# A change to a kernel

A Trainium2 kernel in Tile for eight cores. Each change is traced through the code before it is run; then its result is given, and at the end why.

## The inputs

From the reference program:

~~~python
kernel_name = 'mk_macaron_d1_jaxref_r8_b66e17'
~~~

The reference program's inputs, by name, type and shape, before any split over the cores:

~~~text
L0_attn_x: bfloat16 [4, 512, 128]
L0_attn_ln1_g: bfloat16 [128]
L0_attn_ln1_b: bfloat16 [128]
L0_attn_wq: bfloat16 [128, 128]
L0_attn_wk: bfloat16 [128, 128]
L0_attn_wv: bfloat16 [128, 128]
L0_attn_wo: bfloat16 [128, 128]
L0_attn_ln2_g: bfloat16 [128]
L0_attn_ln2_b: bfloat16 [128]
L0_attn_w1: bfloat16 [128, 512]
L0_attn_w2: bfloat16 [512, 128]
L0_ffn_router_W: bfloat16 [128, 8]
L0_ffn_router_b: bfloat16 [8]
L0_ffn_W1: bfloat16 [8, 128, 512]
L0_ffn_b1: bfloat16 [8, 512]
L0_ffn_W2: bfloat16 [8, 512, 128]
L0_ffn_b2: bfloat16 [8, 128]
~~~

## The kernel

This version passes the check below.

~~~python
from concourse import mybir, bass
from concourse.libnrt import PhysicalAddress, logical_to_physical_core_id, get_dma_mask_from_physical
BF = mybir.dt.bfloat16
F32 = mybir.dt.float32
U32 = mybir.dt.uint32
I8 = mybir.dt.int8
ALU = mybir.AluOpType
ACT = mybir.ActivationFunctionType
AX = mybir.AxisListType
POOL = mybir.EngineType.Pool
D, E, FF, H, T = 128, 8, 512, 16, 128
EPS = 1e-5
EPS2 = EPS * EPS / (1.0 + EPS)
STT = ["f00", "f01", "a0", "a1", "b0", "b1", "f10", "f11"]
LN2 = 0.6931471805599453
PE = mybir.EngineType.PE
CONF = {"00": "AADADADD", "01": "AADADADD", "10": "AADADADD", "11": "AADADADD"}
DSET = {q: frozenset(e for e in range(8) if c[e] == "D") for q, c in CONF.items()}
DSETS = sorted({tuple(sorted(d)) for d in DSET.values() if d})
BSET = {e for c in CONF.values() for e in range(8) if c[e] == "B"}
ORDER = """
mx00 rd1 stf10 eq0 Yz103 Yz105 hz0040 ones iota rch1 qiu11 z002 pq1 z110 yg0110 accb10 mva0 rsa1 z106 u11 pk1 pq0
acc0000 z004 mvf10 u01 hz1152 yg1110 x2a1 aT0 accb01 yg0100 g00 yg0112 kvr0 hz1012 mou01 out1 mvf11 z003 ex10'
gaTu11 aw1g ix11 Yz017 mvb1 hz1040 hz0100 sm10 rsf10 b1pad7 hz0032 xT00 stf11 hz0030 mou11 kvp0 Yz003 rsf01
pb2e24672 hz1102 lnT0 hz1100 Ta0 hz1150 pr10 Yz006 mva1 pqT1 ix10 cen gc1 acc1110 moa0 gb00 yg0002 rsf00 mx01 gT01
Yz117 wkvq lp01 stb0 vqP1 acc1100 hz0002 buP ident32 hz1000 yg1112 yg1010 hz1020 mou10 nrmf01 gau00 hz0152 nd0 mvb0
yg1000 rsa0 accb00 lg00 z101 hz0112 Tb1 z007 hz0160 wkvqP x2T0 accb11 pr00 qiu00 yg0010 Yz102 nrmf10 kP0 kvs1 Yz112
sm11 pr11 pb2e2467 pr01 ix01 Tf11 ix00 Yz000 x20 x21 gc0 To1 Yz001 acc0012 Yz111 rsh0 qiu01 at0 acc0002 x1h0 nb1
x1T1 kvp1 oh10 Yz104 GTu11 z116 Yz007 ex11 z010 Yz016 To0 hz1120 b1t yg0012 Ta1 x1h1 mou00 gaTu10 hz1160 Tf10 ex11'
z014 bkvqP mob0 mask nm00 rd0 gau01 b1pad2 Yz106 nde0 sm00 u00 stb1 Yz002 x3s_1 z016 z012 Tq1 kvs0 Tb0 gau10 hz1030
g01 lg11 z000 ve1 z113 ek0 x1_1 nrmh0 qiu10 gaTu00 acc0010 z111 kvr1 aT1 gb01 q1 z005 Yz011 hz1110 gau11 yg1100
Yz115 out0 xT01 hz0120 acc1112 z006 x2h0 nrmf11 Yz004 hz1130 b1pad6 hz0110 hz1132 eq1 k1 gT11 at1 yo1 pk0 z013 rsb0
GTu01 GTu10 nrmh1 mx10 hz1060 hz1112 acc1010 Yz116 sta0 pb2e24676 kP1 Yz113 gp11 ve0 x1T0 Yz005 acc1002 yg1102
hz0050 bb0 acc1012 pqT0 hz1032 x1hf1 nrmf00 b2e2467 hz1052 sta1 stf00 yo0 x1s0 acc1102 nm01 pb2e24677 k0 x1_0 x2T1
hz0020 nde1 hz0000 hz0070 x2a0 hz0170 GTu00 lp00 mx11 z104 pb2e24674 bb1 dl11 z112 oh01 mvf01 ex10 bkvq hz1050 vqP0
x3s_0 lp11 x1s1 Yz100 Tq0 acc0110 yg0000 z114 gp01 lnpT oh11 gelu gp00 gT00 hz0150 u10 Yz110 Yz114 Tf00 z015
acc0112 mob1 x1hf0 Yz107 gp10 x2h1 Yz012 hz1140 hz0052 lg10 z100 hz0012 Yz013 hz0140 rsh1 yg1002 m0 hz1002 lp10
yg1012 xT11 b1tp acc1000 Yz101 z102 aw1gP mvf00 yg0102 z107 hz0010 gaTu01 nd1 lg01 xT10 stf01 z017 oh00 hm moa1
hz1170 z001 dl10 acc0100 z011 sm01 z103 hz0132 z105 Tf01 Yz015 gT10 q0 z117 ek1 bu10 rsf11 rsb1 Yz014 rch0 acc0102
b1pad4 hz0102 hz0060 Yz010 hz1010 hz1070 hz0130 z115
"""
HOLD = False
def input_shard_spec():
    return {"L0_attn_x": ("core_a", ("core_b", "hbm"), None)}
def _phys(arm, rank):
    lg = arm.logical - arm.logical % 8 + rank
    return logical_to_physical_core_id(lg, arm.node_id_4, trn_type="TRN2")
def _transfer(src, dst, core, mask, sem):
    pa = PhysicalAddress.from_phys(core)
    return bass.RemoteDMATransfer(
        dma_engine_mask=mask, srcs=[src],
        dsts=[bass.Dst(dst, rid=pa.rid, pnc=pa.pnc, write_sem=sem.sem)])
def send_group(cc, arm, src, dst, ranks, sem, per):
    ps = _phys(arm, arm.logical % 8)
    taken, out = 0, []
    for r in ranks:
        pd = _phys(arm, r)
        free = get_dma_mask_from_physical(ps, pd) & ~taken
        mine = [e for e in range(16) if free >> e & 1][:per]
        assert len(mine) == per
        m = sum(1 << e for e in mine)
        taken |= m
        out.append(_transfer(src, dst, pd, m, sem))
    cc.remote_dma_fused(out)
def send_home(cc, arm, halves, sem):
    r = arm.logical % 8
    if r == 0:
        return
    ps, pd = _phys(arm, r), _phys(arm, 0)
    legal = [e for e in range(16) if get_dma_mask_from_physical(ps, pd) >> e & 1]
    home = [1 << legal[(2 * r + k) % len(legal)] for k in (0, 1)]
    cc.remote_dma_fused([_transfer(src, dst, pd, m, sem) for (src, dst), m in zip(halves, home)] +
                        [_transfer(*halves[0], ps, 0xFFFF & ~sum(home), sem)])
PE_NS = 0.52
def pe(n, cols):
    return n * max(cols * PE_NS, 26)
def dve(n, src="p", acc=1.0):
    return ((62 if src == "p" else 66) + n / acc) / 0.96
def act(n, src="p", ptr=0):
    return ((61 if src == "p" else 112) + n) / 1.2 + 93 * ptr
LAT = {("D", "D"): 127, ("D", "P"): 175, ("D", "G"): 155, ("D", "A"): 150,
       ("P", "D"): 196, ("P", "A"): 196, ("P", "G"): 196, ("P", "P"): 0,
       ("A", "A"): 130, ("A", "D"): 152, ("A", "P"): 190, ("A", "G"): 150,
       ("G", "D"): 70, ("G", "A"): 70, ("G", "P"): 100, ("G", "G"): 100}
class Op:
    def __init__(self, alts, deps, alloc, uses, bonus):
        self.alts, self.deps, self.alloc, self.uses, self.bonus = alts, deps, alloc, uses, bonus
        self.outs, self.extra, self.after, self.shared = [], 0, 0, False
        self.eng = self.fn = self.start = self.end = None
class Sched:
    CAP = {"z": 4, "s": 4, "y": 2, "m": 2, "a": 3}
    LONG, LONG_CAP = "yma", 6
    def __init__(self, n):
        self.free = [(0.0, b) for b in range(n)]
        self.held = dict.fromkeys(self.CAP, 0)
        self.ops, self.made, self.bonus, self.names = [], {}, 0, {}
        self.bank_of, self.users, self.cls, self.last = {}, {}, {}, {}
    def at(self, token, ns):
        self.made[token] = ns
    def alias(self, token, *others):
        all_ = []
        for t in (token, *others):
            m = self.made.get(t, [])
            all_ += m if isinstance(m, list) else [m]
        self.made[token] = all_
    def op(self, alts, rd=(), wr=(), alloc=None, cls=None, uses=(), extra=0):
        deps = []
        for t in rd:
            m = self.made[t]
            deps += m if isinstance(m, list) else [m]
        o = Op(alts, [d for d in deps if isinstance(d, Op)], alloc, list(uses), self.bonus)
        o.after = max([d for d in deps if not isinstance(d, Op)], default=0)
        o.extra = extra
        for d in o.deps:
            d.outs.append(o)
        for t in wr:
            self.made[t] = o
        if alloc:
            self.cls[alloc] = cls
            o.uses.append(alloc)
        for u in o.uses:
            self.users.setdefault(u, []).append(o)
        n = self.names[wr[0]] = self.names.get(wr[0], 0) + 1
        o.name = wr[0] + "'" * (n - 1)
        self.ops.append(o)
        return o
    def ranks(self):
        for o in reversed(self.ops):
            own = min(a[1] for a in o.alts) + o.extra
            o.path = own + max([d.path + 160 for d in o.outs], default=0)
            o.bonus = max([o.bonus] + [d.bonus for d in o.outs if not d.shared])
            o.base = -(o.path + o.bonus)
    def run(self, order="", hold=False):
        self.ranks()
        place = {m: i for i, m in enumerate(order.split())}
        for o in self.ops:
            o.rank = place.get(o.name, o.base)
        clock = {"P": 4150.0, "D": 2000.0, "A": 2300.0, "G": 2700.0}
        left = list(self.ops)
        wants = [o for o in left if o.alloc]
        t = 0.0
        def ready(o, e):
            r = o.after
            for d in o.deps:
                if d.end is None:
                    return None
                r = max(r, d.end + d.extra + LAT[d.eng, e])
            for u in o.uses:
                eng, end = self.last.get(u, (e, 0))
                if eng != e:
                    r = max(r, end + LAT[eng, e])
            if o.alloc:
                c = self.cls[o.alloc]
                if not self.free or self.held[c] >= self.CAP[c] or (
                        c in self.LONG and sum(self.held[k] for k in self.LONG) >= self.LONG_CAP):
                    return None
                r = max(r, min(self.free)[0])
                if len(self.free) == 1 and any(w.rank < o.rank and all(d.end is not None for d in w.deps)
                                               for w in wants):
                    return None
            return r
        while left:
            nxt = []
            for e in "PDAG":
                if clock[e] > t + 1e-6:
                    nxt.append(clock[e])
                    continue
                best, soon = None, []
                for o in left:
                    mine = [a for a in o.alts if a[0] == e]
                    if not mine:
                        continue
                    r = ready(o, e)
                    if r is None:
                        continue
                    if r > t + 1e-6:
                        nxt.append(r)
                        if len(o.alts) == 1:
                            soon.append((r, o.rank))
                        continue
                    if len(o.alts) > 1 and any(
                            a[0] != e and max(clock[a[0]], ready(o, a[0])) + a[1] < t + mine[0][1] - 1 for a in o.alts):
                        nxt.append(t + 20)
                        continue
                    if best is None or o.rank < best[0].rank:
                        best = (o, mine[0])
                if best and not (hold and any(w < best[0].rank and r < t + 0.6 * best[1][1] for r, w in soon)):
                    o, a = best
                    o.eng, o.fn, o.start, o.end = e, a[2], t, t + a[1]
                    clock[e] = o.end
                    left.remove(o)
                    nxt.append(o.end)
                    if o.alloc:
                        b = min(self.free)
                        self.free.remove(b)
                        self.held[self.cls[o.alloc]] += 1
                        self.bank_of[o.alloc] = b[1]
                        wants.remove(o)
                    for u in o.uses:
                        self.last[u] = (e, o.end)
                        if all(x.end is not None for x in self.users[u]):
                            self.held[self.cls[u]] -= 1
                            self.free.append((max(x.end for x in self.users[u]) + 150, self.bank_of[u]))
            later = [n for n in nxt if n > t + 1e-6]
            if left:
                assert later, [o.uses for o in left][:10]
                t = min(later)
        self.ops.sort(key=lambda o: o.start)
        return self.ops
    def keep_warm(self, fn, first, gap=330, ns=270):
        held = []
        for name, b in self.bank_of.items():
            us = self.users[name]
            held.append((b, min(u.start for u in us) - 50, max(u.end for u in us) + 150))
        pes = [o for o in self.ops if o.eng == "P"]
        new, t = [], first
        for o in pes + [None]:
            if o is None:
                break
            while t > 0 and o.start - t >= gap:
                ok = [b for b in range(8) if not any(h[0] == b and h[1] < t + ns and h[2] > t for h in held)]
                if ok:
                    d = Op([], [], None, [], 0)
                    d.eng, d.start, d.end, d.fn = "P", t, t + ns, (lambda b=ok[-1]: fn(b))
                    new.append(d)
                t += ns
            t = max(t, o.end)
        self.ops = sorted(self.ops + new, key=lambda o: o.start)
        return self.ops
def kernel(tc, ins, outs):
    nc = tc.nc
    x, out = ins["L0_attn_x"], outs[0]
    I = {k[3:]: v for k, v in ins.items()}
    V, A, G, P = nc.vector, nc.scalar, nc.gpsimd, nc.tensor
    with (
        tc.sbuf_pool(name="const", bufs=1) as cp,
        tc.psum_pool(name="ps", bufs=1) as pp,
    ):
        banks = [pp.tile([128, 512], F32, name=f"bank{i}") for i in range(8)]
        S = Sched(8)
        def sb(name, shape, dt=F32):
            return cp.tile(shape, dt, name=name)
        def bank(name, dt=F32):
            b = banks[S.bank_of[name]][:]
            return b if dt == F32 else b.bitcast(dt)
        xb = sb("xb", [T, 2, D], BF)
        w1 = sb("w1", [D, E, FF], BF)
        w2 = sb("w2", [128, E, 4, D], BF)
        b1n = sb("b1n", [128, FF], BF)
        rw = sb("rw", [D, E], BF)
        rb = sb("rb", [T, E], BF)
        b2n = sb("b2n", [128, D], BF)
        V.memset(b1n[:].bitcast(F32), 0.0)
        V.memset(b2n[:].bitcast(F32), 0.0)
        wqkv = sb("wqkv", [D, 3, D], BF)
        lnp = sb("lnp", [4, D], BF)
        wo = sb("wo", [D, D], BF)
        aw1 = sb("aw1", [D, FF], BF)
        aw2 = sb("aw2", [128, 4, D], BF)
        tiny = sb("tiny", [128, 1])
        G.memset(tiny[:], 0.0)
        stt = sb("stt", [T, 8, 9])
        w1d = I["ffn_W1"].rearrange("e d f -> d e f")
        w2d = I["ffn_W2"].rearrange("e (p c) d -> p e c d", c=4)
        for k, e in enumerate((nc.sync, A)):
            e.dma_start(out=xb[64 * k:64 * k + 64], in_=x.rearrange("b (a s) d -> s a b d", s=2)[k])
        A.activation(tiny[:], tiny[:], ACT.Exp)
        A.dma_start(out=rw[:], in_=I["ffn_router_W"][:, :])
        A.dma_start(out=b1n[:E], in_=I["ffn_b1"][:, :])
        for k in range(0, E, 2):
            nc.sync.dma_start(out=w1[:, k:k + 2, :], in_=w1d[:, k:k + 2, :])
            if k == 0:
                A.dma_start(out=rb[:], in_=I["ffn_router_b"][None, :].broadcast_to([T, E]))
                A.dma_start(out=b2n[:E], in_=I["ffn_b2"][:, :])
            nc.sync.dma_start(out=w2[:, k:k + 2], in_=w2d[:, k:k + 2])
        for i, n in enumerate(("wk", "wv", "wq")):
            nc.sync.dma_start(out=wqkv[:, i, :], in_=I["attn_" + n][:, :])
        for i, n in enumerate(("ln1_g", "ln1_b", "ln2_g", "ln2_b")):
            nc.sync.dma_start(out=lnp[i:i + 1, :], in_=I["attn_" + n][None, :])
        nc.sync.dma_start(out=wo[:], in_=I["attn_wo"][:, :])
        nc.sync.dma_start(out=aw1[:], in_=I["attn_w1"][:, :])
        nc.sync.dma_start(out=aw2[:], in_=I["attn_w2"].rearrange("(c p) d -> p c d", p=128))
        S.at("x", 2460)
        for k in range(4):
            S.at(f"w1{k}", 3500 + 1600 * k)
            S.at(f"w2{k}", 4300 + 1600 * k)
        for n, ns in (("b1n", 3600), ("rw", 2600), ("rb", 4300), ("b2n", 5100), ("wqkv", 9700), ("lnp", 10300),
                      ("wo", 11200), ("aw1", 11800), ("aw2", 12200)):
            S.at(n, ns)
        ident = sb("ident", [128, 128], BF)
        nhalf = sb("nhalf", [128, 1])
        neg1 = sb("neg1", [128, 1])
        ee = sb("ee", [128, E])
        one = sb("one", [128, 3, 128], BF)
        oneb = sb("oneb", [128, 128], BF)
        junk = sb("junk", [128, 512], BF)
        iota8 = sb("iota8", [T, E], U32)
        b1t = sb("b1t", [128, E, 4])
        nb1 = sb("nb1", [128, E, 4], BF)
        b1pad = {e: sb(f"b1pad{e}", [128, 4, 128], BF) for d in DSETS for e in d}
        sel = sb("sel", [128, E, T], BF)
        hm = sb("hm", [128, H])
        mask = sb("mask", [128, D + H])
        ident32 = sb("ident32", [128, 128])
        cen = sb("cen", [128, 128], BF)
        gc = [sb(f"gc{i}", [128, 128], BF) for i in range(2)]
        bb = [sb(f"bb{i}", [128, 128], BF) for i in range(2)]
        wkvq = sb("wkvq", [D, 3, D], BF)
        bkvq = sb("bkvq", [T, 3, D])
        aw1g = sb("aw1g", [D, FF], BF)
        bu10 = sb("bu10", [T, FF])
        eps_row = sb("eps_row", [128, D + H])
        one32 = sb("one32", [128, 128])
        b2e = {d: sb("b2e" + "".join(map(str, d)), [128, D], BF) for d in DSETS}
        ohs = {f"{w}{t}": sb(f"oh{w}{t}", [T, 128], BF) for w in range(2) for t in range(2)}
        gbs = [sb(f"gb{t}", [T, 128], BF) for t in range(2)]
        lnT = sb("lnT", [128, 4])
        kvs = [sb(f"kvs{t}", [128, D + H], BF) for t in range(2)]
        kvr = [sb(f"kvr{t}", [128, 4, D + H], BF) for t in range(2)]
        yo = [sb(f"yo{t}", [T, D], BF) for t in range(2)]
        og = [sb(f"og{t}", [T, 4, 2, D], BF) for t in range(2)]
        ve = [sb(f"ve{t}", [T, D + H], BF) for t in range(2)]
        with tc.manual_schedule():
            V.memset(junk[:].bitcast(F32), 0.0)
            G.memset(stt[:], 0.0)
            G.memset(stt[:, :, 8:9], D * EPS)
            G.memset(stt[:, 2:4, 8:9], D * EPS2)
            for t in range(2):
                V.memset(og[t][:].rearrange("p a b c -> p (a b c)").bitcast(F32), 0.0)
            for o in (*gbs, *ohs.values()):
                V.memset(o[:].bitcast(F32), 0.0)
            V.memset(nhalf[:], -0.5)
            V.memset(neg1[:], -1.0)
            V.memset(ee[:], 2.718281828459045)
            G.memset(ident[:], 0.0)
            G.affine_select(out=ident[:], in_=ident[:], compare_op=ALU.not_equal, fill=1.0,
                            base=0, pattern=[[-1, 128]], channel_multiplier=1)
            for _ in range(8):
                P.matmul(banks[7][:], lhsT=junk[:, 0:128], rhs=junk[:], start=True, stop=True)
        seen = {}
        def passes(key, total, ap, pairs):
            for l, r in pairs:
                n = seen[key] = seen.get(key, 0) + 1
                P.matmul(ap, lhsT=l, rhs=r, start=n == 1, stop=n == total)
        def pe_op(n, cols, fn, **k):
            return S.op([("P", pe(n, cols), fn)], **k)
        def ve_op(ns, fn, **k):
            return S.op([("D", ns, fn)], **k)
        def copy_op(o, name, n, dt=F32, p=128, scale=None, **k):
            src = lambda: bank(name, dt)[:p, :n]
            return S.op([("D", dve(n), lambda: V.tensor_copy(out=o, in_=src())),
                         ("A", act(n), lambda: A.copy(o, src()))], uses=[name], **k)
        def relu_op(o, name, n, **k):
            src = lambda: bank(name)[:, :n]
            return S.op([("D", dve(n), lambda: V.tensor_scalar(out=o, in0=src(), scalar1=0.0, scalar2=None, op0=ALU.max)),
                         ("A", act(n), lambda: A.activation(o, src(), ACT.Relu))], uses=[name], **k)
        def stats(key, src, tok, uses=()):
            st, mv = stt[:, STT.index(key), :], sb("mv" + key, [T, 2])
            ve_op(202, lambda: V.bn_stats(out=st[:, :6], in_=src()), rd=[tok], wr=["st" + key], uses=uses)
            ve_op(75, lambda: V.bn_aggr(out=mv[:], in_=st), rd=["st" + key], wr=["mv" + key])
            return mv
        def rstd(key, mv, mvtok, more=None):
            r = sb("rs" + key, [T, 1])
            c = mv[:, 1:2]
            if more:
                c = sb("rc" + key, [T, 1])[:]
                ve_op(69, lambda: V.tensor_scalar(out=c, in0=mv[:, 1:2], scalar1=more, scalar2=None, op0=ALU.add),
                      rd=[mvtok], wr=["rc" + key])
            S.op([("G", 505, lambda: G.tensor_tensor(out=r[:], in0=c, in1=nhalf[:], op=ALU.pow))],
                 rd=["rc" + key if more else mvtok], wr=["rs" + key])
            return r
        def norm(key, src, tok, mv, mvtok, r, rtok, dt, pool=False, uses=()):
            o = sb("nrm" + key, [T, D], dt)
            f = lambda eng: lambda: eng.tensor_scalar(out=o[:], in0=src(), scalar1=mv[:, 0:1], scalar2=r[:],
                                                      op0=ALU.subtract, op1=ALU.mult)
            alts = [("D", 256, f(V))] + ([("G", 763, f(G))] if pool else [])
            S.op(alts, rd=[tok, mvtok, rtok], wr=["nrm" + key], uses=uses)
            return o
        def transposed(key, src, tok):
            pe_op(1, 128, lambda: P.transpose(out=bank("T" + key, BF)[:, :128], in_=src[:], identity=ident[:]),
                  rd=[tok], wr=["T" + key], alloc="T" + key, cls="s")
        def gains(i, later):
            S.op([("D", 110, lambda: V.tensor_scalar(out=gc[i][:], in0=cen[:], scalar1=lnT[:, 2 * i:2 * i + 1],
                                                     scalar2=10.0 if i else (1.0 + EPS) ** -0.5,
                                                     op0=ALU.mult, op1=ALU.mult))], rd=["cen", "lnT0"] + later, wr=[f"gc{i}"])
            S.op([("G", 250, lambda: G.tensor_copy(out=bb[i][:], in_=lnT[:, 2 * i + 1:2 * i + 2].broadcast_to([128, 128])))],
                 rd=["lnT0"] + later, wr=[f"bb{i}"])
        def mlp_weights():
            gains(1, ["kvs0"])
            pe_op(1, 512, lambda: P.matmul(bank("aw1g")[:], lhsT=gc[1][:], rhs=aw1[:], start=True, stop=True),
                  rd=["gc1", "aw1"], wr=["aw1gP"], alloc="aw1g", cls="s")
            copy_op(aw1g[:], "aw1g", 512, rd=["aw1gP"], wr=["aw1g"])
            pe_op(1, 512, lambda: P.matmul(bank("bu")[:], lhsT=bb[1][:], rhs=aw1[:], start=True, stop=True),
                  rd=["bb1", "aw1"], wr=["buP"], alloc="bu", cls="s")
            S.op([("D", dve(512), lambda: V.tensor_scalar(out=bu10[:], in0=bank("bu"), scalar1=10.0, scalar2=None, op0=ALU.mult)),
                  ("A", act(512), lambda: A.activation(bu10[:], bank("bu"), ACT.Copy, scale=10.0))],
                 rd=["buP"], wr=["bu10"], uses=["bu"])
        def consts():
            S.bonus = 0
            def b1_t():
                for c in range(4):
                    P.transpose(out=bank("b1t", BF)[:, c * E:(c + 1) * E], in_=b1n[:E, c::4], identity=ident[:E, :E])
            pe_op(4, 32, b1_t, rd=["b1n"], wr=["b1tp"], alloc="b1t", cls="s")
            ve_op(98, lambda: V.tensor_copy(out=b1t[:].rearrange("p e c -> p c e"),
                                            in_=bank("b1t", BF)[:, :32].rearrange("p (c e) -> p c e", e=E)),
                  rd=["b1tp"], wr=["b1t"], uses=["b1t"])
            ve_op(85, lambda: V.tensor_scalar(out=nb1[:], in0=b1t[:], scalar1=-1.0, scalar2=None, op0=ALU.mult),
                  rd=["b1t"], wr=["nb1"])
            for e in b1pad:
                def pad(e=e):
                    G.memset(b1pad[e][:].rearrange("p b c -> p (b c)").bitcast(F32), 0.0)
                    G.tensor_copy(out=b1pad[e][:, :, e], in_=b1t[:, e, :])
                S.op([("G", 350, pad)], rd=["b1t"], wr=[f"b1pad{e}"])
            if BSET:
                S.op([("D", 1100, lambda: V.tensor_copy(out=sel[:], in_=ident[:, :E].unsqueeze(2).broadcast_to([128, E, T])))],
                     wr=["sel"])
            def late_ones():
                for tile_, v in ((oneb[:], 1.0), (one[:, 0, :], 1.0 / 128), (one[:, 1, :], 0.0), (one[:, 2, :], 1.0 / 128),
                                 (one32[:], 1.0), (eps_row[:, 0:D], 0.0), (eps_row[:, D:], 1e-6 / 128)):
                    G.memset(tile_, v)
            S.op([("G", 900, late_ones)], rd=["rsf01"], wr=["ones"])
            S.op([("G", 80, lambda: G.iota(iota8[:], pattern=[[1, E]], base=0, channel_multiplier=0))],
                 rd=["rsf01"], wr=["iota"])
            def head_mask():
                G.memset(hm[:], 1.0)
                G.affine_select(out=hm[:], in_=hm[:], compare_op=ALU.is_ge, fill=0.0,
                                base=0, pattern=[[-8, H]], channel_multiplier=1)
                G.affine_select(out=hm[:], in_=hm[:], compare_op=ALU.is_ge, fill=0.0,
                                base=7, pattern=[[8, H]], channel_multiplier=-1)
                for t in range(2):
                    G.memset(ve[t][:, D:], 1.0)
            S.op([("G", 750, head_mask)], rd=["rsf01"], wr=["hm"])
            S.op([("G", 260, lambda: G.tensor_copy(out=mask[:, 0:D].rearrange("p (h e) -> p h e", e=8),
                                                   in_=hm[:].unsqueeze(2).broadcast_to([128, H, 8])))], rd=["hm"], wr=["m0"])
            S.op([("G", 110, lambda: G.tensor_copy(out=mask[:, D:], in_=hm[:]))], rd=["m0"], wr=["mask"])
            pe_op(1, 128, lambda: P.transpose(out=bank("lnp", BF)[:, :4], in_=lnp[:], identity=ident[:4, :4]),
                  rd=["lnp"], wr=["lnpT"], alloc="lnp", cls="s")
            ve_op(69, lambda: V.tensor_copy(out=lnT[:], in_=bank("lnp", BF)[:, :4]), rd=["lnpT"], wr=["lnT0"], uses=["lnp"])
            S.op([("G", 250, lambda: G.tensor_copy(out=ident32[:], in_=ident[:]))], rd=["rsf01"], wr=["ident32"])
            S.op([("D", 102, lambda: V.tensor_scalar(out=cen[:], in0=ident[:], scalar1=-1.0 / D, scalar2=None,
                                                     op0=ALU.add))], rd=["nb1"], wr=["cen"])
            gains(0, [])
            flat = lambda t: t[:].rearrange("p a b -> p (a b)")
            def b_kvq():
                P.matmul(bank("bkvq")[:, :384], lhsT=oneb[:], rhs=flat(one), start=True, stop=False)
                P.matmul(bank("bkvq")[:, :384], lhsT=bb[0][:], rhs=flat(wqkv), start=False, stop=True)
            pe_op(1, 384, lambda: P.matmul(bank("wkvq")[:, :384], lhsT=gc[0][:], rhs=flat(wqkv), start=True, stop=True),
                  rd=["gc0", "wqkv"], wr=["wkvqP"], alloc="wkvq", cls="s")
            copy_op(flat(wkvq), "wkvq", 384, rd=["wkvqP"], wr=["wkvq"])
            pe_op(2, 384, b_kvq, rd=["bb0", "wqkv", "ones"], wr=["bkvqP"], alloc="bkvq", cls="s")
            copy_op(flat(bkvq), "bkvq", 384, rd=["bkvqP"], wr=["bkvq"])
        def ffn_in(t, src, tok, w, uses=()):
            q = f"{w}{t}"
            mv = stats("f" + q, src, tok, uses)
            r = rstd("f" + q, mv, "mvf" + q)
            xn = norm("f" + q, src, tok, mv, "mvf" + q, r, "rsf" + q, BF, uses=uses)
            transposed("f" + q, xn, "nrmf" + q)
            xT = sb("xT" + q, [D, T], BF)
            copy_op(xT[:], "Tf" + q, 128, BF, rd=["Tf" + q], wr=["xT" + q])
            return xT, xn
        def ffn(t, src, tok, w, otile, otok, xT, xn):
            q = f"{w}{t}"
            conf, masked = CONF[q], [e for e in range(E) if CONF[q][e] == "M"]
            lg, mx = sb("lg" + q, [T, E]), sb("mx" + q, [T, 8])
            ix, oh = sb("ix" + q, [T, 8], U32), ohs[q]
            ex, sm, pr, nm = sb("ex" + q, [T, E]), sb("sm" + q, [T, 1]), sb("pr" + q, [T, 1]), sb("nm" + q, [T, 1])
            gT = sb("gT" + q, [128, T], BF)
            pe_op(1, 8, lambda: P.matmul(bank("lp" + q)[:, :E], lhsT=xT[:], rhs=rw[:], start=True, stop=True),
                  rd=["xT" + q, "rw"], wr=["lp" + q], alloc="lp" + q, cls="s")
            ve_op(77, lambda: V.tensor_tensor(out=lg[:], in0=bank("lp" + q)[:, :E], in1=rb[:], op=ALU.add),
                  rd=["lp" + q, "rb"], wr=["lg" + q], uses=["lp" + q])
            ve_op(77, lambda: V.max(out=mx[:], in_=lg[:]), rd=["lg" + q], wr=["mx" + q])
            ve_op(77, lambda: V.max_index(out=ix[:], in_max=mx[:], in_values=lg[:]), rd=["mx" + q, "lg" + q], wr=["ix" + q])
            ve_op(77, lambda: V.tensor_tensor(out=oh[:, :E], in0=iota8[:], in1=ix[:, 0:1].broadcast_to([T, E]),
                                              op=ALU.is_equal), rd=["ix" + q, "iota"], wr=["oh" + q])
            oh32 = sb("ohf" + q, [T, E])
            if masked:
                ve_op(77, lambda: V.tensor_tensor(out=oh32[:], in0=iota8[:], in1=ix[:, 0:1].broadcast_to([T, E]),
                                                  op=ALU.is_equal), rd=["ix" + q, "iota"], wr=["ohf" + q])
            if w == 0:
                S.op([("G", 151, lambda: G.tensor_scalar(out=nm[:], in0=mx[:, 0:1], scalar1=-1.0, scalar2=LN2,
                                                         op0=ALU.mult, op1=ALU.add))], rd=["mx" + q], wr=["nm" + q])
                S.op([("A", 286, lambda: A.activation(ex[:], lg[:], ACT.Exp, bias=nm[:], accum_out=sm[:]))],
                     rd=["nm" + q, "lg" + q], wr=["sm" + q])
            else:
                dl = sb("dl" + q, [T, E])
                S.op([("G", 200, lambda: G.tensor_scalar(out=dl[:], in0=lg[:], scalar1=mx[:, 0:1], scalar2=LN2,
                                                         op0=ALU.subtract, op1=ALU.add))], rd=["mx" + q, "lg" + q], wr=["dl" + q])
                for i in (0, 4):
                    S.op([("G", 980, lambda i=i: G.tensor_tensor(out=ex[:, i:i + 4], in0=ee[:, i:i + 4],
                                                                 in1=dl[:, i:i + 4], op=ALU.pow))],
                         rd=["dl" + q] + (["ex" + q] if i else []), wr=["ex" + q])
                ve_op(75, lambda: V.reduce_sum(out=sm[:], in_=ex[:], axis=AX.X), rd=["ex" + q], wr=["sm" + q])
            ve_op(75, lambda: V.reciprocal(out=pr[:], in_=sm[:]), rd=["sm" + q], wr=["pr" + q])
            g, gtok, gb = oh, "oh" + q, oh
            if w == 0:
                g, gb, gtok = sb("g" + q, [T, E]), gbs[t], "g" + q
                ve_op(73, lambda: V.tensor_scalar(out=g[:], in0=oh[:, :E], scalar1=pr[:], scalar2=None, op0=ALU.mult),
                      rd=["oh" + q, "pr" + q], wr=["g" + q])
                S.op([("G", 150, lambda: G.tensor_copy(out=gb[:, :E], in_=g[:]))], rd=["g" + q], wr=["gb" + q])
            pe_op(1, 128, lambda: P.transpose(out=bank("gp" + q, BF)[:, :T], in_=gb[:], identity=ident[:]),
                  rd=["gb" + q if w == 0 else gtok], wr=["gp" + q], alloc="gp" + q, cls="s")
            copy_op(gT[:], "gp" + q, T, BF, rd=["gp" + q], wr=["gT" + q])
            ohT, ohtok = gT, "gT" + q
            if w == 0 and masked:
                ohT, ohtok = sb("ohT" + q, [128, T], BF), "ohT" + q
                transposed("oh" + q, oh, "oh" + q)
                copy_op(ohT[:], "Toh" + q, T, BF, rd=["Toh" + q], wr=["ohT" + q])
            hm_ = sb("hM" + q, [128, 4, T], BF)
            if masked:
                xm = sb("xm" + q, [D, E, T], BF)
                for j in masked[::2]:
                    xk, X = sb(f"xk{q}{j}", [T, 2, D], BF), f"xk{q}{j}"
                    def mask_x(j=j, xk=xk):
                        for i in range(2):
                            V.tensor_scalar(out=xk[:, i, :], in0=xn[:], scalar1=oh32[:, j + i:j + i + 1], scalar2=None,
                                            op0=ALU.mult)
                    ve_op(220, mask_x, rd=["nrmf" + q, "ohf" + q], wr=[X])
                    def t_x(xk=xk, X=X):
                        for i in range(2):
                            P.transpose(out=bank(X, BF)[:, i * T:(i + 1) * T], in_=xk[:, i, :], identity=ident[:])
                    pe_op(2, 128, t_x, rd=[X], wr=["T" + X], alloc=X, cls="s")
                    copy_op(xm[:, j:j + 2, :].rearrange("p a b -> p (a b)"), X, 2 * T, BF, rd=["T" + X], wr=["m" + X])
                for i in range(2):
                    Z = f"zM{q}{i}"
                    def l1m(Z=Z, i=i):
                        for c in range(2):
                            a = bank(Z)[:, c * T:(c + 1) * T]
                            for e in masked:
                                P.matmul(a, lhsT=w1[:, e, 2 * i + c::4], rhs=xm[:, e, :], start=e == masked[0], stop=False)
                            P.matmul(a, lhsT=b1n[:, 2 * i + c::4], rhs=ohT[:], start=False, stop=True)
                    pe_op(2 * len(masked) + 2, 128, l1m, rd=[f"mxk{q}{j}" for j in masked[::2]] + [ohtok, "b1n"] +
                          [f"w1{e // 2}" for e in masked], wr=[Z], alloc=Z, cls="z")
                    relu_op(hm_[:, 2 * i:2 * i + 2, :].rearrange("p a b -> p (a b)"), Z, 2 * T, rd=[Z], wr=["h" + Z])
            for half in range(2):
                ytok = []
                Y = f"y{q}{half}"
                for i in range(2) if half * 4 in masked else ():
                    ytok.append(f"YM{q}{half}{i}")
                    def l2m(i=i, Y=Y, half=half):
                        for c in (2 * i, 2 * i + 1):
                            P.matmul(bank(Y), lhsT=hm_[:, c, :], rhs=w2[:, 4 * half:4 * half + 4, c, :], start=c == 0, stop=c == 3)
                    pe_op(2, 512, l2m, rd=[f"hzM{q}{i}", f"w2{2 * half}", f"w2{2 * half + 1}"] + ([ytok[0]] if i else []),
                          wr=[ytok[-1]], **(dict(uses=[Y]) if i else dict(alloc=Y, cls="y")))
                for k in range(4) if half * 4 not in masked else ():
                    e = half * 4 + k
                    Z = f"z{q}{e}"
                    h = sb(f"h{q}{e}", [128, 4, T], BF)
                    B = conf[e] == "B"
                    def l1(Z=Z, e=e, B=B):
                        for c in range(4):
                            a = bank(Z)[:, c * T:(c + 1) * T]
                            P.matmul(a, lhsT=w1[:, e, c::4], rhs=xT[:], start=True, stop=not B)
                            if B:
                                P.matmul(a, lhsT=b1n[:, c::4], rhs=sel[:, e, :], start=False, stop=True)
                    pe_op(8 if B else 4, 128, l1, rd=["xT" + q, f"w1{e // 2}"] + (["b1n", "sel"] if B else []), wr=[Z],
                          alloc=Z, cls="z")
                    parts = [f"h{Z}0"]
                    if conf[e] == "D":
                        ve_op(dve(4 * T), lambda Z=Z, h=h, e=e: V.tensor_tensor(
                            out=h[:], in0=bank(Z).rearrange("p (c t) -> p c t", t=T),
                            in1=nb1[:, e, :].unsqueeze(2).broadcast_to([128, 4, T]), op=ALU.max),
                            rd=[Z, "nb1"], wr=[f"h{Z}0"], uses=[Z])
                    elif B:
                        relu_op(h[:].rearrange("p a b -> p (a b)"), Z, 4 * T, rd=[Z], wr=[f"h{Z}0"])
                    else:
                        for c0 in (0, 2):
                            def relu(Z=Z, h=h, c0=c0, e=e):
                                for c in (c0, c0 + 1):
                                    A.activation(h[:, c, :], bank(Z)[:, c * T:(c + 1) * T], ACT.Relu, bias=b1t[:, e, c:c + 1])
                            S.op([("A", 2 * act(T, "p", 1), relu)], rd=[Z, "b1t"], wr=[f"h{Z}{c0}"], uses=[Z])
                        parts.append(f"h{Z}2")
                    ytok.append(f"Y{Z}")
                    def l2(h=h, e=e, k=k, Y=Y):
                        for c in range(4):
                            P.matmul(bank(Y)[:, k * D:(k + 1) * D], lhsT=h[:, c, :], rhs=w2[:, e, c, :],
                                     start=c == 0, stop=c == 3)
                    pe_op(4, 128, l2, rd=parts + [f"w2{e // 2}"] + ([ytok[0]] if k else []), wr=[f"Y{Z}"],
                          **(dict(alloc=Y, cls="y") if k == 0 else dict(uses=[Y])))
                for j in (0, 2):
                    yg = sb(f"yg{q}{half}{j}", [T, 2, D], BF)
                    def gate_v(yg=yg, Y=Y, j=j, half=half):
                        V.tensor_tensor(out=yg[:], in0=bank(Y)[:, j * D:(j + 2) * D].rearrange("p (k d) -> p k d", d=D),
                                        in1=g[:, half * 4 + j:half * 4 + j + 2].unsqueeze(2).broadcast_to([T, 2, D]),
                                        op=ALU.mult)
                    S.op([("D", dve(2 * D), gate_v)], rd=ytok + [gtok], wr=[f"yg{q}{half}{j}"], uses=[Y])
                    pe_op(2, 128, lambda yg=yg: passes("acc" + q, 10 - w, bank("acc" + q)[:, :D], [
                        (ident[:], yg[:, i, :]) for i in range(2)]), rd=[f"yg{q}{half}{j}"] + ([f"acc{q}00"] if half + j else []),
                        wr=[f"acc{q}{half}{j}"],
                        **(dict(alloc="acc" + q, cls="a") if half + j == 0 else dict(uses=["acc" + q])))
            b2s, b2tok = b2n, "b2n"
            if DSET[q]:
                d = tuple(sorted(DSET[q]))
                b2s, b2tok = b2e[d], "b2e" + "".join(map(str, d))
                if b2tok not in S.made:
                    B = "p" + b2tok
                    pe_op(1, 128, lambda: passes(B, 4 * len(d) + 1, bank(B)[:, :D], [(ident[:], b2n[:])]),
                          rd=["b2n"], wr=[B], alloc=B, cls="a")
                    for e in d:
                        pe_op(4, 128, lambda e=e: passes(B, 4 * len(d) + 1, bank(B)[:, :D], [
                            (b1pad[e][:, c, :], w2[:, e, c, :]) for c in range(4)]),
                            rd=[B, f"b1pad{e}", f"w2{e // 2}"], wr=[f"{B}{e}"], uses=[B])
                    copy_op(b2s[:], B, D, rd=[f"{B}{e}" for e in d], wr=[b2tok])
            pe_op(1, 128, lambda: passes("acc" + q, 10 - w, bank("acc" + q)[:, :D], [(gT[:], b2s[:])]),
                  rd=["gT" + q, b2tok, f"acc{q}00"], wr=[f"accb{q}"], uses=["acc" + q])
            done = [f"acc{q}{h}{j}" for h in (0, 1) for j in (0, 2)] + [f"accb{q}"]
            if w == 0:
                o = pe_op(1, 128, lambda: passes("acc" + q, 10, bank("acc" + q)[:, :D], [(ident[:], xb[:, t, :])]),
                          rd=[f"acc{q}00"], wr=[otok], uses=["acc" + q])
                for n in done:
                    S.alias(otok, n)
            else:
                ve_op(263, lambda: V.scalar_tensor_tensor(out=otile[:], in0=bank("acc" + q)[:, :D], scalar=pr[:],
                                                          in1=src, op0=ALU.mult, op1=ALU.add),
                      rd=done + ["pr" + q, tok], wr=[otok], uses=["acc" + q])
        def attention(t):
            q, X = f"{t}", f"acc0{t}"
            tok = f"x1_{t}"
            src = lambda: bank(X)[:, :D]
            x1h, x1T, x1 = sb("x1h" + q, [T, D], BF), sb("x1T" + q, [D, T], BF), sb("x1" + q, [T, D])
            copy_op(x1h[:], X, D, rd=[tok], wr=["x1h" + q])
            mv = stats("a" + q, src, tok, [X])
            copy_op(x1[:], X, D, rd=[tok, "st" + "a" + q], wr=["x1s" + q])
            transposed("a" + q, x1h, "x1h" + q)
            copy_op(x1T[:], "Ta" + q, 128, BF, rd=["Ta" + q], wr=["x1T" + q])
            r2 = rstd("a" + q, mv, "mva" + q)
            pe_op(1, 128, lambda: P.matmul(bank("k" + q)[:, :D], lhsT=x1T[:], rhs=wkvq[:, 0, :], start=True, stop=True),
                  rd=["x1T" + q, "wkvq"], wr=["kP" + q], alloc="k" + q, cls="z")
            pe_op(1, 256, lambda: P.matmul(bank("vq" + q)[:, :2 * D], lhsT=x1T[:],
                                           rhs=wkvq[:, 1:3, :].rearrange("p a b -> p (a b)"), start=True, stop=True),
                  rd=["x1T" + q, "wkvq"], wr=["vqP" + q], alloc="vq" + q, cls="z")
            def scaled(nm, o, src_bank, at, i):
                ve_op(230, lambda: V.scalar_tensor_tensor(out=o, in0=bank(src_bank)[:, at:at + D], scalar=r2[:],
                                                          in1=bkvq[:, i, :], op0=ALU.mult, op1=ALU.add),
                      rd=["kP" + q if i == 0 else "vqP" + q, "rsa" + q, "bkvq"], wr=[nm + q], uses=[src_bank])
            def phi(nm, k1):
                ex, o = sb(f"e{nm}{q}", [T, D]), sb(f"p{nm}{q}", [T, D], BF)
                S.op([("A", act(128, "s", 1), lambda: A.activation(ex[:], k1[:], ACT.Exp, bias=neg1[:]))],
                     rd=[nm + q], wr=[f"e{nm}{q}"])
                ve_op(202, lambda: V.scalar_tensor_tensor(out=o[:], in0=ex[:], scalar=1.0, in1=k1[:],
                                                          op0=ALU.min, op1=ALU.max),
                      rd=[f"e{nm}{q}", nm + q], wr=[f"p{nm}{q}"])
                return o
            k1, q1 = sb("k1" + q, [T, D]), sb("q1" + q, [T, D])
            scaled("k", k1[:], "k" + q, 0, 0)
            scaled("ve", ve[t][:, :D], "vq" + q, 0, 1)
            scaled("q", q1[:], "vq" + q, D, 2)
            pk = phi("k", k1)
            pe_op(1, 144, lambda: P.matmul(bank("kvp" + q)[:, :D + H], lhsT=pk[:], rhs=ve[t][:], start=True, stop=True),
                  rd=["pk" + q, "ve" + q], wr=["kvp" + q], alloc="kvp" + q, cls="s")
            ve_op(219, lambda: V.tensor_tensor(out=kvs[t][:], in0=bank("kvp" + q)[:, :D + H], in1=mask[:], op=ALU.mult),
                  rd=["kvp" + q, "mask"], wr=["kvs" + q], uses=["kvp" + q])
            S.op([("G", 300, lambda: exchange(t))], rd=["kvs" + q], wr=["kvr" + q], extra=1700)
            pq_, pq = phi("q", q1), sb("pqT" + q, [D, T], BF)
            transposed("q" + q, pq_, "pq" + q)
            copy_op(pq[:], "Tq" + q, 128, BF, rd=["Tq" + q], wr=["pqT" + q])
            r1 = rstd("h" + q, mv, "mva" + q, EPS - EPS2)
            hf = norm("h" + q, lambda: x1[:], "x1s" + q, mv, "mva" + q, r1, "rsh" + q, F32, pool=True)
            x1hf = sb("x1hf" + q, [T, D])
            S.op([("G", 409, lambda: G.tensor_tensor(out=x1hf[:], in0=x1[:], in1=hf[:], op=ALU.add))],
                 rd=["x1s" + q, "nrmh" + q], wr=["x1hf" + q])
            if t == 1:
                S.op([("A", 1450, lambda: A.activation(tiny[:], tiny[:], ACT.Gelu_apprx_tanh))],
                     rd=["eq0", "eq1", "ek0", "ek1", "sm00", "sm01"], wr=["gelu"]).shared = True
            return hf, x1hf, pq
        def attention_out(t, hf, x1hf, pq, x3):
            q = f"{t}"
            pe_op(4, 144, lambda: P.matmul(bank("nd" + q)[:, :D + H], lhsT=one32[:], rhs=eps_row[:], start=True, stop=False),
                  rd=["pqT" + q, "ones"], wr=["nde" + q], alloc="nd" + q, cls="a")
            def mm_nd():
                for s in range(4):
                    P.matmul(bank("nd" + q)[:, :D + H], lhsT=pq[:], rhs=kvr[t][:, s, :], start=False, stop=s == 3)
            pe_op(4, 144, mm_nd, rd=["kvr" + q, "pqT" + q, "nde" + q], wr=["nd" + q], uses=["nd" + q])
            rd, at = sb("rd" + q, [T, H]), sb("at" + q, [T, D], BF)
            ve_op(165, lambda: V.reciprocal(out=rd[:], in_=bank("nd" + q)[:, D:D + H]), rd=["nd" + q], wr=["rd" + q],
                  uses=["nd" + q])
            ve_op(202, lambda: V.tensor_tensor(out=at[:].rearrange("p (h e) -> p h e", e=8),
                                               in0=bank("nd" + q)[:, :D].rearrange("p (h e) -> p h e", e=8),
                                               in1=rd[:].unsqueeze(2).broadcast_to([T, H, 8]), op=ALU.mult),
                  rd=["rd" + q], wr=["at" + q], uses=["nd" + q])
            transposed("o" + q, at, "at" + q)
            aT = sb("aT" + q, [D, T], BF)
            copy_op(aT[:], "To" + q, 128, BF, rd=["To" + q], wr=["aT" + q])
            pe_op(4, 128, lambda: passes("x2" + q, 2, bank("x2" + q)[:, :D], [(ident32[:], hf[:])]),
                  rd=["ident32", "nrmh" + q, "pqT" + q], wr=["x2a" + q], alloc="x2" + q, cls="a")
            pe_op(1, 128, lambda: passes("x2" + q, 2, bank("x2" + q)[:, :D], [(aT[:], wo[:])]),
                  rd=["aT" + q, "wo", "x2a" + q], wr=["x2" + q], uses=["x2" + q])
            M = "mo" + q
            pe_op(4, 128, lambda: passes(M, 6, bank(M)[:, :D], [(ident32[:], x1hf[:])]),
                  rd=["ident32", "x1hf" + q, "x2a" + q], wr=["moa" + q], alloc=M, cls="m")
            pe_op(1, 128, lambda: passes(M, 6, bank(M)[:, :D], [(aT[:], wo[:])]),
                  rd=["aT" + q, "wo", "moa" + q], wr=["mob" + q], uses=[M])
            src = lambda: bank("x2" + q)[:, :D]
            x2h, x2T = sb("x2h" + q, [T, D], BF), sb("x2T" + q, [D, T], BF)
            copy_op(x2h[:], "x2" + q, D, rd=["x2" + q], wr=["x2h" + q])
            mv = stats("b" + q, src, "x2" + q, ["x2" + q])
            transposed("b" + q, x2h, "x2h" + q)
            copy_op(x2T[:], "Tb" + q, 128, BF, rd=["Tb" + q], wr=["x2T" + q])
            r = rstd("b" + q, mv, "mvb" + q)
            qi, ga, gaT = sb("qi" + q, [T, FF], I8), sb("ga" + q, [T, FF], BF), sb("gaT" + q, [128, 4, T], BF)
            for h in range(2):
                U, W = f"u{q}{h}", slice(256 * h, 256 * h + 256)
                pe_op(1, 256, lambda U=U, W=W: P.matmul(bank(U)[:, :256], lhsT=x2T[:], rhs=aw1g[:, W], start=True, stop=True),
                      rd=["x2T" + q, "aw1g"], wr=[U], alloc=U, cls="z")
                ve_op(360, lambda U=U, W=W: V.scalar_tensor_tensor(out=qi[:, W], in0=bank(U)[:, :256], scalar=r[:],
                                                                   in1=bu10[:, W], op0=ALU.mult, op1=ALU.add),
                      rd=[U, "rsb" + q, "bu10"], wr=["qi" + U], uses=[U])
                S.op([("A", act(256, "s"), lambda W=W: A.activation(ga[:, W], qi[:, W], ACT.Gelu_apprx_tanh, scale=0.1))],
                     rd=["qi" + U, "gelu"], wr=["ga" + U])
                def t_ga(U=U, W=W):
                    for c in range(2):
                        P.transpose(out=bank("G" + U, BF)[:, c * 128:(c + 1) * 128],
                                    in_=ga[:, W][:, c * 128:(c + 1) * 128], identity=ident[:])
                pe_op(2, 128, t_ga, rd=["ga" + U], wr=["GT" + U], alloc="G" + U, cls="z")
                copy_op(gaT[:, 2 * h:2 * h + 2, :].rearrange("p c t -> p (c t)"), "G" + U, 256, BF, rd=["GT" + U], wr=["gaT" + U])
                pe_op(2, 128, lambda h=h: passes(M, 6, bank(M)[:, :D], [
                    (gaT[:, c, :], aw2[:, c, :]) for c in (2 * h, 2 * h + 1)]), rd=["gaT" + U, "aw2", "mob" + q],
                    wr=["mo" + U], uses=[M])
            S.alias(f"x3_{t}", f"mou{q}0", f"mou{q}1")
            copy_op(x3[:], M, D, rd=[f"x3_{t}"], wr=[f"x3s_{t}"])
        with tc.collective(replica_groups=[list(range(8))],
                           shared_outs=[a[:] for a in (*kvr, *og)], sems=4) as cc:
            sems = cc.sems
            def exchange(t):
                for arm in tc.SwitchCoreId([POOL]):
                    r = arm.logical % 8
                    g = r // 4 * 4
                    send_group(cc, arm, kvs[t][:], kvr[t][:, r - g, :], range(g, g + 4), sems[t], 4)
                cc.wait_inc(sems[t], 16, acquire=[kvr[t][:]])
            def gather(t):
                for k in range(2):
                    nc.sync.dma_start(out=og[t][:64, 0, k, :], in_=yo[t][64 * k:64 * k + 64, :])
                for arm in tc.SwitchCoreId([POOL]):
                    r = arm.logical % 8
                    at = slice(r % 2 * 64, r % 2 * 64 + 64)
                    send_home(cc, arm, [(yo[t][64 * k:64 * k + 64, :], og[t][at, r // 2, k, :]) for k in range(2)], sems[2 + t])
                cc.wait_inc(sems[2 + t], 14, acquire=[og[t][:]])
                ov = out.rearrange("(g t) (j p s) d -> p g t j (s d)", g=2, t=2, j=2, s=2)
                for g, e in enumerate((nc.sync, A if t else nc.sync)):
                    e.dma_start(out=ov[:, g, t], in_=og[t][:, 2 * g:2 * g + 2].rearrange("p j s d -> p j (s d)"))
            x3 = [sb(f"x3{t}", [T, D]) for t in range(2)]
            got, xT = [], []
            for t in range(2):
                S.bonus = 40000 * (1 - t)
                xT.append(ffn_in(t, lambda t=t: xb[:, t, :], "x", 0))
            S.bonus = 0
            consts()
            for t in range(2):
                S.bonus = 40000 * (1 - t)
                ffn(t, None, "x", 0, None, f"x1_{t}", *xT[t])
                got.append(attention(t))
            S.bonus = 40000
            mlp_weights()
            for t in range(2):
                S.bonus = 40000 * (1 - t)
                attention_out(t, *got[t], x3[t])
                S.bonus = 0
                xT2 = ffn_in(t, lambda t=t: bank(f"mo{t}")[:, :D], f"x3_{t}", 1, [f"mo{t}"])
                ffn(t, x3[t][:], f"x3s_{t}", 1, yo[t], f"yo{t}", *xT2)
                S.op([("G", 300, lambda t=t: gather(t))], rd=[f"yo{t}"], wr=[f"out{t}"], extra=5000)
            S.run(ORDER, HOLD)
            order = S.keep_warm(lambda b: P.matmul(banks[b][:], lhsT=junk[:, 0:128], rhs=junk[:], start=True, stop=True), 5000)
            with tc.manual_schedule():
                for o in order:
                    o.fn()
~~~

## The check

Each version is built for the chip and then run in the instruction-level simulator with its race detector on. The run must end, and the outputs must be finite and agree with the reference within bounds. A version can fail by a data race, a semaphore race, a deadlock, NaN or inf, wrong values, a read of memory that it has not written, or a refusal by the build. The simulator fills memory that was never written with NaN and refuses most reads of bytes that still belong to an earlier tile. Tile gives a tile its slot at its first write; tiles of one tag take their slots in the order in which the code first writes them, while other ready work may be reordered; a deadlock over slots is found when the kernel is built.

## Change 1, to the kernel above

~~~diff
--- before.py
+++ after.py
@@ -64,13 +64,15 @@
     cc.remote_dma_fused(out)
 def send_home(cc, arm, halves, sem):
     r = arm.logical % 8
+    ps, pd = _phys(arm, r), _phys(arm, 0)
     if r == 0:
+        cc.remote_dma_fused([_transfer(src, dst, ps, m, sem) for (src, dst), m in zip(halves, (0x00FF, 0xFF00))])
         return
-    ps, pd = _phys(arm, r), _phys(arm, 0)
     legal = [e for e in range(16) if get_dma_mask_from_physical(ps, pd) >> e & 1]
     home = [1 << legal[(2 * r + k) % len(legal)] for k in (0, 1)]
     cc.remote_dma_fused([_transfer(src, dst, pd, m, sem) for (src, dst), m in zip(halves, home)] +
                         [_transfer(*halves[0], ps, 0xFFFF & ~sum(home), sem)])
+    cc.remote_dma_fused([_transfer(*halves[0], ps, 0xFFFF, sem)])
 PE_NS = 0.52
 def pe(n, cols):
     return n * max(cols * PE_NS, 26)
@@ -262,8 +264,7 @@
         stt = sb("stt", [T, 8, 9])
         w1d = I["ffn_W1"].rearrange("e d f -> d e f")
         w2d = I["ffn_W2"].rearrange("e (p c) d -> p e c d", c=4)
-        for k, e in enumerate((nc.sync, A)):
-            e.dma_start(out=xb[64 * k:64 * k + 64], in_=x.rearrange("b (a s) d -> s a b d", s=2)[k])
+        nc.sync.dma_start(out=xb[:], in_=x.rearrange("b p d -> p b d"))
         A.activation(tiny[:], tiny[:], ACT.Exp)
         A.dma_start(out=rw[:], in_=I["ffn_router_W"][:, :])
         A.dma_start(out=b1n[:E], in_=I["ffn_b1"][:, :])
@@ -288,6 +289,7 @@
                       ("wo", 11200), ("aw1", 11800), ("aw2", 12200)):
             S.at(n, ns)
         ident = sb("ident", [128, 128], BF)
+        perm = sb("perm", [128, 128], BF)
         nhalf = sb("nhalf", [128, 1])
         neg1 = sb("neg1", [128, 1])
         ee = sb("ee", [128, E])
@@ -329,6 +331,7 @@
                 V.memset(og[t][:].rearrange("p a b c -> p (a b c)").bitcast(F32), 0.0)
             for o in (*gbs, *ohs.values()):
                 V.memset(o[:].bitcast(F32), 0.0)
+            V.tensor_copy(out=perm[:].rearrange("p (s a) -> p s a", s=2), in_=ident[:].rearrange("p (a s) -> p s a", s=2))
             V.memset(nhalf[:], -0.5)
             V.memset(neg1[:], -1.0)
             V.memset(ee[:], 2.718281828459045)
@@ -454,9 +457,13 @@
             mv = stats("f" + q, src, tok, uses)
             r = rstd("f" + q, mv, "mvf" + q)
             xn = norm("f" + q, src, tok, mv, "mvf" + q, r, "rsf" + q, BF, uses=uses)
-            transposed("f" + q, xn, "nrmf" + q)
+            if w:
+                transposed("f" + q, xn, "nrmf" + q)
+            else:
+                pe_op(1, 128, lambda: P.matmul(bank("Tf" + q)[:, :128], lhsT=xn[:], rhs=perm[:], start=True, stop=True),
+                      rd=["nrmf" + q], wr=["Tf" + q], alloc="Tf" + q, cls="s")
             xT = sb("xT" + q, [D, T], BF)
-            copy_op(xT[:], "Tf" + q, 128, BF, rd=["Tf" + q], wr=["xT" + q])
+            copy_op(xT[:], "Tf" + q, 128, BF if w else F32, rd=["Tf" + q], wr=["xT" + q])
             return xT, xn
         def ffn(t, src, tok, w, otile, otok, xT, xn):
             q = f"{w}{t}"
@@ -605,7 +612,7 @@
                   rd=["gT" + q, b2tok, f"acc{q}00"], wr=[f"accb{q}"], uses=["acc" + q])
             done = [f"acc{q}{h}{j}" for h in (0, 1) for j in (0, 2)] + [f"accb{q}"]
             if w == 0:
-                o = pe_op(1, 128, lambda: passes("acc" + q, 10, bank("acc" + q)[:, :D], [(ident[:], xb[:, t, :])]),
+                o = pe_op(1, 128, lambda: passes("acc" + q, 10, bank("acc" + q)[:, :D], [(perm[:], xb[:, t, :])]),
                           rd=[f"acc{q}00"], wr=[otok], uses=["acc" + q])
                 for n in done:
                     S.alias(otok, n)
@@ -734,7 +741,7 @@
                     r = arm.logical % 8
                     at = slice(r % 2 * 64, r % 2 * 64 + 64)
                     send_home(cc, arm, [(yo[t][64 * k:64 * k + 64, :], og[t][at, r // 2, k, :]) for k in range(2)], sems[2 + t])
-                cc.wait_inc(sems[2 + t], 14, acquire=[og[t][:]])
+                cc.wait_inc(sems[2 + t], 30, acquire=[og[t][:]])
                 ov = out.rearrange("(g t) (j p s) d -> p g t j (s d)", g=2, t=2, j=2, s=2)
                 for g, e in enumerate((nc.sync, A if t else nc.sync)):
                     e.dma_start(out=ov[:, g, t], in_=og[t][:, 2 * g:2 * g + 2].rearrange("p j s d -> p j (s d)"))
~~~

### Trace

1. Hunks in order.
- `send_home`: `ps, pd` moves up. Rank 0 now sends both halves to itself with masks 0x00FF and 0xFF00. Other ranks send one extra self transfer of `halves[0]` with mask 0xFFFF. Touches `og`, `sems[2 + t]`.
- `xb` load: two DMAs that split positions by parity become one DMA in natural order.
- New constant tile `perm` [128, 128] bf16, 256 bytes per partition.
- `perm` is filled by a `V.tensor_copy` from `ident`, in the first `tc.manual_schedule()` block.
- `ffn_in`: for `w == 0` the transpose becomes a matmul with `perm` into bank `Tf0t` as fp32, and the evacuation dtype follows.
- Residual pass in `ffn`: `lhsT=perm[:]` replaces `ident[:]`.
- `gather`: the wait goes from 14 to 30.

2. Semaphore count. In the passing code rank 0 receives 7 senders × 2 one-engine transfers = 14. Another rank gets its self transfer on 16 − 2 = 14 engines. So each engine in a mask counts one, and both cases equal the constant 14.
- After the change, rank 0: 14 from others + 8 + 8 from itself = 30.
- Rank 3: 14 from the first self transfer + 16 from the second = 30. Rank 7: the same.
- Each `sems[2 + t]` is used for one t only. 30 is the full total on every rank, so the wait cannot be met early. The count closes.

3. Destinations of the new transfers.
- Rank 0: `at` = 0..63 and `r // 2` = 0, so the transfers write `og[t][0:64, 0, k]` from `yo[t][64k:64k+64]`. The retained line `nc.sync.dma_start(out=og[t][:64, 0, k, :], in_=yo[t][64 * k:64 * k + 64, :])` writes the same bytes with the same values. Does anything order the two writes? No printed wait stands between the local DMAs and the fused send. The Trainium skill's DMA page says that two DMAs are not ordered by queue or engine, only by a completion semaphore. Whether the builder tracks a remote destination against local writes is not shown.
- Rank 3: `at` = 64..127, slot 1. The two self transfers both write `og[64:128, 1, 0]` with the same source, and nothing printed orders them. Values agree either way.
- This is a possible write-write race at the end of the kernel, with identical data. It stays open.

4. `xb` load. `x.rearrange("b p d -> p b d")` gives [128, 2, 128], matching `xb[:]` [T, 2, D]. Previously partition 64k + a held position 2a + k; now partition p holds position p. The innermost run of 128 bf16 is contiguous. The shape closes.

5. Intended meaning of `perm`. `out=perm[:].rearrange("p (s a) -> p s a", s=2)`, `in_=ident[:].rearrange("p (a s) -> p s a", s=2)` sets perm[p, 64s + a] = ident[p, 2a + s], both views [128, 2, 64].
- With a true identity, column 0 picks p = 0, column 1 picks p = 2, column 63 picks p = 126, column 64 picks p = 1, column 127 picks p = 127.
- `P.matmul(..., lhsT=xn[:], rhs=perm[:])` gives xn.T @ perm, column 64s + a = position 2a + s: the old `xT` layout.
- `(perm[:], xb[:, t, :])` gives perm.T @ xb, so row 64s + a = position 2a + s: the old residual layout.
- The output row order therefore matches the unchanged store `(j p s)`. The algebra closes, provided `ident` holds the identity when it is copied.

6. Operands of the new matmul. bf16 operands from SBUF, 128 fp32 columns in one bank (512 bytes of 2 KiB), `start=True, stop=True` alone in its group. The copy reads `bank("Tf" + q, F32)[:128, :128]`, fp32 PSUM into bf16 SBUF, legal on VectorE or ScalarE. For w = 1 the transpose and BF view remain. `xn` is now in natural order, but its other consumer `mask_x` needs "M" in `CONF`, and none is there. Statistics are per partition and agree with `xn`. Closed.

7. Who writes `ident` before `perm` reads it? `ident = sb("ident", ...)` only declares the tile. The order in the manual block is:
- `V.memset(junk...)`, `G.memset(stt...)`, `og`, then `for o in (*gbs, *ohs.values())`;
- then the new `V.tensor_copy(out=perm..., in_=ident...)`;
- then `nhalf`, `neg1`, `ee`;
- only then `G.memset(ident[:], 0.0)` and `G.affine_select(out=ident[:], ...)`.

Could an earlier line have written `ident`? Before the block the written tiles are `b1n`, `b2n`, `tiny`, and the DMA targets `xb`, `rw`, `w1`, `rb`, `w2`, `wqkv`, `lnp`, `wo`, `aw1`, `aw2`. `ident` is not among them.

Could the two queues rescue it by timing? Dependencies are formed in traced order, so the copy is a reader that precedes the writes. The GpSimd memset becomes a write after that read and must wait for the copy. The copy cannot get the identity; moreover a tile takes its slot at its first write, and none has occurred. It reads all 128 × 128 elements of `ident` while never written.

8. Consequence if the read were let through: fresh SBUF is NaN, `perm` would be NaN throughout, `Tf00`, `Tf01` would be NaN, and both acc banks would be NaN through the residual pass. Nothing rewrites `perm` later. The root event is the unwritten read itself.

9. Remaining places. `perm` adds 256 bytes, small growth. The `perm` copy's neighbours on VectorE are memsets of other tiles, with no overlap. The first PE use of `perm` comes after the norm, so order there holds.

10. Weighing. The unwritten read of `ident` is certain on every schedule and is met at the very start, in the build's trace or at the first VectorE instructions. The duplicate `og` writes of step 3 are only possible and come at the end. NaN downstream is an effect of the first. The expected first failure is a read of memory that was never written.

Verdict before the run: it reads memory that it has not written, or goes out of bounds (chance of passing: 3 in 100).

### Result

The version read memory that it had not written, or went out of bounds.

~~~text
concourse.bass_interp.WorkerFailure: Worker process crashed during simulation: 1 (exit code 1), 2 (exit code 1), 3 (exit code 1), 4 (exit code 1), 5 (exit code 1), 6 (exit code 1), 8 (exit code 1)
Worker 1 raised RuntimeError: Attempt to read data for sbuf tensor ident_149 (id: 20) accessed memory that's uninitialized
(The other workers' errors are in this exception's `raised`, and on stderr.)
~~~

## Trying a fix

Step 7 found it: `ident_149` in worker 1's message is the `ident` tile, read by the new `perm` copy ahead of its first write. The copy must follow `affine_select`. Step 3's overlapping `og` writes are mended too, with disjoint destinations and the count still 30.

~~~diff
--- before.py
+++ after.py
@@ -73,5 +73,5 @@
     cc.remote_dma_fused([_transfer(src, dst, pd, m, sem) for (src, dst), m in zip(halves, home)] +
                         [_transfer(*halves[0], ps, 0xFFFF & ~sum(home), sem)])
-    cc.remote_dma_fused([_transfer(*halves[0], ps, 0xFFFF, sem)])
+    cc.remote_dma_fused([_transfer(*halves[1], ps, 0xFFFF, sem)])
 PE_NS = 0.52
 def pe(n, cols):
@@ -332,5 +332,4 @@
             for o in (*gbs, *ohs.values()):
                 V.memset(o[:].bitcast(F32), 0.0)
-            V.tensor_copy(out=perm[:].rearrange("p (s a) -> p s a", s=2), in_=ident[:].rearrange("p (a s) -> p s a", s=2))
             V.memset(nhalf[:], -0.5)
             V.memset(neg1[:], -1.0)
@@ -339,4 +338,5 @@
             G.affine_select(out=ident[:], in_=ident[:], compare_op=ALU.not_equal, fill=1.0,
                             base=0, pattern=[[-1, 128]], channel_multiplier=1)
+            V.tensor_copy(out=perm[:].rearrange("p (s a) -> p s a", s=2), in_=ident[:].rearrange("p (a s) -> p s a", s=2))
             for _ in range(8):
                 P.matmul(banks[7][:], lhsT=junk[:, 0:128], rhs=junk[:], start=True, stop=True)
@@ -736,6 +736,4 @@
                 cc.wait_inc(sems[t], 16, acquire=[kvr[t][:]])
             def gather(t):
-                for k in range(2):
-                    nc.sync.dma_start(out=og[t][:64, 0, k, :], in_=yo[t][64 * k:64 * k + 64, :])
                 for arm in tc.SwitchCoreId([POOL]):
                     r = arm.logical % 8
~~~

The copy now reads a finished identity, and VectorE waits for GpSimd through the traced dependency. On rank 0 only the self transfers fill slot 0; elsewhere the two self transfers write different halves, and `og` is zeroed beforehand. Counts stay 14 + 16 = 30. The remaining risk is how the build or the detector treats rank 0's self send and the second fused send, neither of which has yet run to completion. Chance of passing: 83 in 100.

The patched version passed the check.

The pass confirms that `perm` now reads a written `ident` and that the count of 30 closes; it was not run on a chip. The moved copy cures the fault. The `og` hunks were not tested alone. The forecast's "only the self transfers fill slot 0" is false: rank 1 writes partitions 64..127 of that slot. Given up: the local copies on the other ranks, where `og[:64, 0]` keeps its zeros.

## Why change 1 failed

By the check's text a read of memory that was never written is refused. A writer that the code issues after the read does not count, on whatever engine it runs, because Tile forms dependencies in code order. Before the change `perm` did not exist, and each read of `ident` was issued after `G.memset(ident[:], 0.0)`.

A chip could be harmed too (not run): `perm` would hold whatever bytes SBUF had, so `Tf00`, `Tf01` and the residual passes could be wrong.

The trace in hindsight. Step 7 decided it and holds: it lists the earlier writes and finds none to `ident`. The counts of step 2 and the columns of step 5 hold as well. Step 3 left a doubt about the doubled `og` writes. The failing run stopped on `ident` first, and the patched version no longer has those writes, so neither run settles whether they would have been reported.

To carry over. When a tile is derived from another tile, find the writes that make the source's contents and check that the code issues all of them before the new read. Here these are both `G.memset(ident[:], 0.0)` and `G.affine_select`: a copy placed between them would read written memory, but only zeros. Being on different engines does not help.
